# A change to a kernel

A Trainium2 kernel in raw Bass. Each change is traced through the code before it is run; then its result is given, and at the end why.

## The inputs

From the reference program:

~~~python
kernel_name = 'mk_flamingo_gated_d1_seqx_r4_825e32'
~~~

The reference program's inputs, by name, type and shape:

~~~text
x: float32 [4, 512, 512]
ctx_1024: float32 [4, 512, 256]
g_xattn: float32 [1]
g_ffn: float32 [1]
L0_xattn_Wq: float32 [128, 256]
L0_xattn_bq: float32 [128]
L0_xattn_Wk: float32 [128, 256]
L0_xattn_bk: float32 [128]
L0_ffn_W_up: float32 [2048, 512]
L0_ffn_W_gate: float32 [2048, 512]
L0_ffn_W_down: float32 [512, 2048]
~~~

## The kernel

This version passes the check below. Parts that the changes do not touch are left out, as marked.

~~~python
from contextlib import ExitStack
import concourse.bass as bass
from concourse import mybir
def gated_block_kernel(nc, x, xT, ctxT, wqkT, bqk, gates, wugT, wdT, x1_dram, out):
    F32, F16, BF16 = mybir.dt.float32, mybir.dt.float16, mybir.dt.bfloat16
    ALU, ACT, AX = mybir.AluOpType, mybir.ActivationFunctionType, mybir.AxisListType
    P = 128
    NB, ROWS, DM = x.shape
    NC = ctxT.shape[2]
    KD = DM // P
    NT = ROWS // P
    NE = wdT.shape[1]
    WCOLS = NE * KD * P
    NABS = 4
    ACOLS = WCOLS // NABS
    NU = NE // 2
    NN = 2 * NU
    UC = 2 * KD * P
    LN_EPS, Q_EPS = 1e-5, 1e-8
    NWARM = 8
    XS = 2.0 ** 8
    HS = 2.0 ** -3
    MAGIC = 1.5 * 2.0 ** 23
# ... lines 24 to 26 left out
    with stack:
        def sb(name, shape, dt=F32):
            return stack.enter_context(nc.sbuf_tensor(name, shape, dt))
        def sem(name):
            return stack.enter_context(nc.semaphore(name))
        x_sb = sb("x_sb", [P, NB * NT * DM])
# ... lines 33 to 39 left out
        t3_sb = sb("t3_sb", [P, 1024])[:, :]
# ... lines 41 to 44 left out
        NG = NB * NT
        small = sb("small", [P, 200])
        used = [0]
        def cut(n):
            used[0] += n
            return small[:, used[0] - n:used[0]]
        bqk_sb, gate_sb, tanh_sb, warm = (cut(2) for _ in range(4))
# ... lines 52 to 59 left out
        su, kap0, kap, c0, c1, c_out = (cut(1) for _ in range(6))
        at_sb = [sh[:, j * 2048:(j + 1) * 2048] for j in range(2)]
        ctx_sb, q_sb, k_sb = sh[:, 4096:5120], sh[:, 5120:5632], sh[:, 5632:6144]
# ... lines 63 to 65 left out
        t_d = x_sb[:, 2 * NT * DM:4 * NT * DM].bitcast(BF16)
# ... lines 67 to 69 left out
        pair = [stack.enter_context(nc.psum_tensor(f"pair{j}", [P, 1024], F32)) for j in range(4)]
        bank = [pair[j // 2][:, (j % 2) * 512:(j % 2 + 1) * 512] for j in range(8)]
        ps_q, ps_k = bank[0], bank[1]
        ps_e, ps_x = bank[2:4], bank[4:6]
        ps_pt, ps_x2t = bank[6], bank[7]
        ps_c = (pair[0], pair[3])
        ps_y, ps_z = pair[1], pair[2]
        d_bias, d_gate, d_out, d_spill = (sem(n) for n in ("d_bias", "d_gate", "d_out", "d_spill"))
# ... lines 78 to 80 left out
        d_x = [sem(f"d_x{b}") for b in range(NB)]
# ... lines 82 to 86 left out
        s_id, s_const, s_tanh, s_abs, s_red, s_thr, s_coef, s_tot, s_cf = (
            sem(n) for n in ("s_id", "s_const", "s_tanh", "s_abs", "s_red", "s_thr", "s_coef", "s_tot", "s_cf"))
        s_proj, s_e, s_pt, s_xm, s_x2t = (sem(n) for n in ("s_proj", "s_e", "s_pt", "s_xm", "s_x2t"))
        s_qk, s_exp, s_at, s_xf = (sem(n) for n in ("s_qk", "s_exp", "s_at", "s_xf"))
        s_max, s_rz, s_pn, s_bs, s_ln1, s_x1, s_ln2, s_x2n = (
            sem(n) for n in ("s_max", "s_rz", "s_pn", "s_bs", "s_ln1", "s_x1", "s_ln2", "s_x2n"))
        s_pool, s_r1, s_r2 = sem("s_pool"), sem("s_r1"), sem("s_r2")
        s_inv, s_round, s_tern, s_sum = (sem(n) for n in ("s_inv", "s_round", "s_tern", "s_sum"))
        s_beld, s_td, s_dround, s_tda = (sem(n) for n in ("s_beld", "s_td", "s_dround", "s_tda"))
        s_th, s_tl = sem("s_th"), sem("s_tl")
        s_t1, s_t2, s_t3, s_t4 = (sem(n) for n in ("s_t1", "s_t2", "s_t3", "s_t4"))
# ... lines 98 to 104 left out
        s_dt, s_ev, s_shift = sem("s_dt"), sem("s_ev"), sem("s_shift")
        A11, A12, A21, A22, S1, S2, S4, S3 = range(8)
        T_ORDER = ("B11", "B21", "B22", "T3", "T1", "T2", "T4")
        T_ORDER_B = ("B11", "B21", "T1", "B22", "T2", "T3", "T4")
        T_BLK = {"B11": 0, "B21": 1, "B22": 2, "T1": 3, "T2": 4, "T3": 5, "T4": 6}
        HSLOT = {"11": 0, "12": 1, "21": 2, "22": 3}
        LAST_D = NN - 4
        def t_done(n, blk):
            return T_ORDER.index(blk) + 1 if n < NU else 7 + T_ORDER_B.index(blk) + 1
        def x_tile(b, i):
            return x_sb[:, (b * NT + i) * DM:(b * NT + i + 1) * DM]
        def y_tile(b, i):
            return x_tile(b % 2, i)
        def xf_half(b, h):
            return xf[:, b * KD * ROWS + h * 1024:b * KD * ROWS + (h + 1) * 1024]
        def at_batch(b):
            return at_sb[b % 2].rearrange("p (k m) -> p k m", k=KD)
        def pt_bank(b, i):
            return ps_x2t if b == 0 and i % 2 else ps_pt
        def e_bank(b, i):
            return (ps_x if b == 0 and i >= 2 else ps_e)[i % 2]
        def p_rows(b, i):
            if b == 0 and i >= 2:
                return at_sb[1][:, (i % 2) * DM:(i % 2 + 1) * DM]
            return p_sb[i % 2]
        def xt_tile(i):
            return xt_flat[:, i * KD * P:(i + 1) * KD * P].rearrange("p (k t) -> p k t", k=KD)
        def w_unit(m, u):
            return w_sb[:, m * WCOLS + u * UC:m * WCOLS + (u + 1) * UC]
        def a_unit(m, u):
            return wbf[:, m, u * 2 * UC:u * 2 * UC + UC]
        def a_blk(u, a):
            return wbf[:, :, u * 2 * UC + a * 256:u * 2 * UC + (a + 1) * 256]
        def h_part(n, c, lo):
            o = (HSLOT[c] + 4 * lo) * 512
            return h_ring[n % 4][:, o:o + 512]
        def cb(n, c):
            return cbuf[c][n % len(cbuf[c])]
        def d_half_done(n, c):
            return n - 4 - n % 2 + (1 if c in ("12", "22") else 0) + 1
        def hold(eng, s, value):
            eng.wait_ge(s, value)
            eng.nop(nofuse=True)
        block = stack.enter_context(nc.Block())
        @block.sync
        def _(sp):
            def load_ctx(b):
                sp.wait_ge(s_proj, 2 * b)
                sp.dma_start(ctx_sb, ctxT[b].rearrange("p c r -> p (c r)")).then_inc(d_ctx[b], 16)
            def load_x(b):
                sp.dma_start(x_sb[:, b * NT * DM:(b + 1) * NT * DM].rearrange("p (i n) -> p i n", i=NT),
                             x[b].rearrange("(i p) n -> p i n", p=P)).then_inc(d_x[b], 16)
            def load_xt(b, i):
                if b > 0:
                    sp.wait_ge(s_xm, (b - 1) * NT + i + 1)
                sp.dma_start(xt_tile(i), xT[b, i]).then_inc(d_xt[i], 16)
            def load_ug(m, c):
                sp.dma_start(w_sb[:, m * WCOLS + c * ACOLS:m * WCOLS + (c + 1) * ACOLS],
                             wugT[m][:, c * ACOLS:(c + 1) * ACOLS]).then_inc(d_w[m][c], 16)
            def down_cols(c):
                return wdT.rearrange("p e n -> p (e n)")[:, c * ACOLS:(c + 1) * ACOLS]
            def load_down(c):
                if c >= 2:
                    sp.wait_ge(s_abs, 2 * NABS + c)
                sp.dma_start(xf[:, (2 if c == 0 else 3) * ACOLS:(3 if c == 0 else 4) * ACOLS],
                             down_cols(c)).then_inc(d_w[2][c], 16)
            for c in range(NC):
                sp.dma_start(ctx_sb[:, c * ROWS:(c + 1) * ROWS], ctxT[0][:, c]).then_inc(d_ctx0[c], 16)
            sp.dma_start(bqk_sb[:, :], bqk).then_inc(d_bias, 16)
            sp.dma_start(gate_sb[:, :], gates).then_inc(d_gate, 16)
            for i in range(NT):
                load_xt(0, i)
            load_x(0)
            load_ctx(1)
            load_ug(0, 0)
            load_x(1)
            load_ug(0, 1)
            load_ug(0, 2)
# ... lines 183 to 201 left out
            def spill(g):
                sp.wait_ge(s_x1, g + 1)
                sp.dma_start(x1_dram[g // NT - 2, g % NT], x_tile(g // NT, g % NT)).then_inc(d_spill, 16)
            def stage_down(c):
                if c == 0:
                    sp.wait_ge(s_xm, NG)
                elif c == 1:
                    sp.wait_ge(s_td, 4)
                else:
                    sp.wait_ge(s_tda, c - 1)
                sp.dma_start(xt_flat[:, :], down_cols(c)).then_inc(d_dw, 16)
            for g in range(8, NG - 2):
                spill(g)
# ... lines 215 to 219 left out
            def store(b, i):
                sp.wait_ge(s_ev, 24 + b * NT + i + 1)
                return sp.dma_start(out[b, i * P:(i + 1) * P, :], y_tile(b, i))
            for b in range(2):
                for i in range(NT):
                    store(b, i).then_inc(d_half[b], 16)
                sp.wait_ge(d_half[b], 16 * NT)
                sp.wait_ge(d_spill, 16 * 8)
                sp.dma_start(x_sb[:, b * NT * DM:(b + 1) * NT * DM].rearrange("p (i n) -> p i n", i=NT),
                             x1_dram[b].rearrange("i p n -> p i n")).then_inc(d_re[b], 16)
            for t in range(8):
                b, i = (3, t) if t < 4 else (2, t - 4)
                sp.wait_ge(s_ev, 4 * LAST_D + t + 1)
                sp.dma_start(out[b, i * P:(i + 1) * P, :], y_tile(b, i)).then_inc(d_out, 16)
            sp.wait_ge(d_out, 16 * 8)
        @block.gpsimd
        def _(pool):
            pool.memset(ident[:, :], 0.0).then_inc(s_id, 1)
# ... lines 238 to 246 left out
            coefs = [0]
            def step(ins):
                steps[0] += 1
                ins.then_inc(s_pool, 1)
                hold(pool, s_pool, steps[0])
            def coef(ins):
                coefs[0] += 1
                ins.then_inc(s_cf, 1)
                pool.wait_ge(s_cf, coefs[0])
            def rstd1(b, i):
                g = b * NT + i
                hold(pool, s_ln1, g + 1)
                step(pool.tensor_scalar(ve1[:, i:i + 1], mv1[:, i, 1:2], LN_EPS, 1.0, ALU.add, ALU.mult))
                step(pool.tensor_tensor(r1[:, i:i + 1], ve1[:, i:i + 1], mhalf, ALU.pow))
                step(pool.tensor_tensor(tr1[:, i:i + 1], r1[:, i:i + 1], tanh_sb[:, 0:1], ALU.mult))
                pool.tensor_scalar(km1[:, g:g + 1], mv1[:, i, 0:1], tr1[:, i:i + 1], -1.0, ALU.mult, ALU.mult)\
                    .then_inc(s_r1, 1)
            def rstd2(b, i):
                hold(pool, s_ln2, b * NT + i + 1)
                step(pool.tensor_scalar(ve2[:, i:i + 1], mv2[:, i, 1:2], LN_EPS, 1.0, ALU.add, ALU.mult))
                pool.tensor_tensor(r2[:, i:i + 1], ve2[:, i:i + 1], mhalf, ALU.pow).then_inc(s_r2, 1)
            def sum_1(u):
                hold(pool, s_tern, u + 1)
                pool.tensor_tensor(a_blk(u, S1), a_blk(u, A21), a_blk(u, A22), ALU.add).then_inc(s_sum, 1)
            def sum_2(u):
                hold(pool, s_sum, 4 * u + 1)
                pool.tensor_tensor(a_blk(u, S2), a_blk(u, S1), a_blk(u, A11), ALU.subtract).then_inc(s_sum, 1)
            def sums_43(u):
                hold(pool, s_sum, 4 * u + 2)
                pool.tensor_tensor(a_blk(u, S4), a_blk(u, A12), a_blk(u, S2), ALU.subtract).then_inc(s_sum, 1)
                pool.tensor_tensor(a_blk(u, S3), a_blk(u, A11), a_blk(u, A21), ALU.subtract).then_inc(s_sum, 1)
            pool.wait_ge(s_tanh, 1)
            pool.wait_ge(s_const, 5)
            rstd1(0, 0)
            rstd1(0, 1)
            for b in range(NB):
                for i in range(NT):
# ... lines 284 to 288 left out
                    if b == 2 and i == 0:
                        pool.wait_ge(s_red, 2)
                        coef(pool.tensor_scalar(kap0[:, :], scale[:, 0:1], XS / HS, 0.0, ALU.mult, ALU.add))
                        coef(pool.tensor_tensor(kap[:, :], kap0[:, :], mone[:, :], ALU.pow))
                        pool.tensor_scalar(su[:, :], scale[:, 0:1], 1.0 / XS, 0.0, ALU.mult, ALU.add).then_inc(s_coef, 1)
                    if b == 2 and i == 1:
                        sum_1(0)
                        sum_2(0)
                    if b == 2 and i == 2:
                        sums_43(0)
                    if b == 3 and i == 2:
                        sum_1(1)
# ... lines 301 to 308 left out
            coef(pool.tensor_scalar(c1[:, :], scale[:, 2:3], c0[:, :], 1.0 / HS, ALU.mult, ALU.mult))
            pool.tensor_tensor(c_out[:, :], c1[:, :], tanh_sb[:, 1:2], ALU.mult).then_inc(s_coef, 1)
            for u in range(3, NU):
                sum_1(u)
                sum_2(u)
                sums_43(u)
            hold(pool, s_xf, NG)
            hold(pool, s_tl, t_done(0, "T4"))
            pool.tensor_tensor(t3_sb, xf_half(3, 1), xf_half(3, 0), ALU.subtract).then_inc(s_t3, 1)
            hold(pool, s_t3, 2)
            pool.tensor_tensor(xf_half(3, 0), xf_half(3, 0), xf_half(2, 0), ALU.subtract).then_inc(s_t1, 1)
            hold(pool, s_t1, 2)
            hold(pool, s_tl, t_done(NU, "B11"))
            pool.tensor_tensor(xf_half(2, 0), t3_sb, xf_half(2, 0), ALU.add).then_inc(s_t2, 1)
            hold(pool, s_t2, 2)
            hold(pool, s_tl, t_done(NU, "B21"))
            pool.tensor_tensor(xf_half(2, 1), xf_half(2, 1), xf_half(2, 0), ALU.subtract).then_inc(s_t4, 1)
        @block.tensor
        def _(pe):
            def project(b, m):
                if m == 0:
                    pe.wait_ge(d_ctx[b], 16)
                for c in range(NC):
                    last = pe.matmul((ps_q, ps_k)[m], wqk[:, c, m, :], ctx_sb[:, c * ROWS:(c + 1) * ROWS],
                                     start=(c == 0), stop=(c == NC - 1))
                last.then_inc(s_proj, 1)
            def energy(b, i):
                if i == 0:
                    pe.wait_ge(s_qk, b * 2 + 2)
                if i >= 2 and b > 0:
                    pe.wait_ge(s_exp, b * NT + i - 1)
                pe.matmul(e_bank(b, i), q_sb[:, i * P:(i + 1) * P], k_sb, start=True, stop=True).then_inc(s_e, 1)
            def transpose_p(b, i):
                pe.wait_ge(s_pn, b * NT + i + 1)
                if b > 0:
                    pe.wait_ge(s_at, b * NT + i)
                elif i >= 2:
                    pe.wait_ge(s_at, i - 1)
                for k in range(KD):
                    cols = slice(k * P, (k + 1) * P)
                    last = pe.transpose(pt_bank(b, i)[:, cols], p_rows(b, i)[:, cols], ident[:, :])
                last.then_inc(s_pt, 1)
            def mix(b, i):
                if i == 0:
                    pe.wait_ge(s_at, b * NT + NT)
                pe.wait_ge(d_xt[i], (b + 1) * 16)
                if b * NT + i >= 2:
                    pe.wait_ge(s_x1, b * NT + i - 1)
                at = at_batch(b)
                for k in range(KD):
                    last = pe.matmul(ps_x[i % 2], xt_tile(i)[:, k, :], at[:, k, :],
                                     start=(k == 0), stop=(k == KD - 1))
                last.then_inc(s_xm, 1)
            def transpose_x(g):
                pe.wait_ge(s_x2n, g + 1)
                pe.wait_ge(s_xf, g)
                for k in range(KD):
                    last = pe.transpose(ps_x2t[:, k * P:(k + 1) * P], x2n[g % 2][:, k * P:(k + 1) * P], ident[:, :])
                last.then_inc(s_x2t, 1)
            def total(lo, hi, count, at):
                pe.wait_ge(s_abs, count)
                pe.matmul(at[:, 0:hi - lo], ones[:, :], wabs[:, lo:hi], start=True, stop=True).then_inc(s_tot, 1)
            pe.wait_ge(s_id, 2)
            pe.wait_ge(s_const, 5)
            for _ in range(NWARM):
                pe.matmul(ps_x2t[:, 0:P], ident[:, :], ident[:, :], start=True, stop=True)
            for c in range(NC):
                pe.wait_ge(d_qk[c], 16)
                pe.wait_ge(d_ctx0[c], 16)
                for m in range(2):
                    ins = pe.matmul((ps_q, ps_k)[m], wqk[:, c, m, :], ctx_sb[:, c * ROWS:(c + 1) * ROWS],
                                    start=(c == 0), stop=(c == NC - 1))
                    if c == NC - 1:
                        ins.then_inc(s_proj, 1)
            for i in range(NT):
                energy(0, i)
# ... lines 385 to 420 left out
            def product(n, j, dst, a, blk, start):
                u = n % NU
                if n % NU == 0:
                    pe.wait_ge(s_tl, t_done(n, blk))
                hi, lo = xb_hi[:, T_BLK[blk] * 1024:(T_BLK[blk] + 1) * 1024], xb_lo[:, T_BLK[blk] * 1024:(T_BLK[blk] + 1) * 1024]
                for m in range(2):
                    for k in range(2):
                        w = a_unit(m, u) if a < 4 else wbf[:, m, u * 2 * UC + UC:(u + 1) * 2 * UC]
                        o = (a % 4) * 256 + k * P
                        pe.matmul(dst[:, m * 512:(m + 1) * 512], w[:, o:o + P], hi[:, k * 512:(k + 1) * 512],
                                  start=start and k == 0, stop=False, skip_group_check=not start)
                        last = pe.matmul(dst[:, m * 512:(m + 1) * 512], w[:, o:o + P], lo[:, k * 512:(k + 1) * 512],
                                         start=False, stop=k == 1, skip_group_check=not start)
                last.then_inc(s_p[j], 1)
# ... lines 435 to 448 left out
            def product2(n):
                if n == 0:
                    pe.wait_ge(s_exp, NG)
                else:
                    pe.wait_ge(s_c["11"], n)
                product(n, 2, ps_y, A12, "B21", True)
            def product5(n):
                if n == 0:
                    pe.wait_ge(s_x1, NG)
                else:
                    pe.wait_ge(s_c["12"], n)
                if n < NU:
                    pe.wait_ge(s_sum, 4 * n + 1)
                product(n, 5, ps_z, S1, "T1", True)
            def product6(n):
                pe.wait_ge(s_cp1, n + 1)
                if n < NU:
                    pe.wait_ge(s_sum, 4 * n + 2)
                product(n, 6, ps_c[n % 2], S2, "T2", False)
            def product3(n):
                pe.wait_ge(s_cp5, n + 1)
                if n < NU:
                    pe.wait_ge(s_sum, 4 * n + 3)
                product(n, 3, ps_z, S4, "B22", False)
            def product7(n):
                pe.wait_ge(s_cu2, n + 1)
                if n < NU:
                    pe.wait_ge(s_sum, 4 * n + 4)
                product(n, 7, ps_c[n % 2], S3, "T3", False)
            def product4(n):
                pe.wait_ge(s_c["22"], n + 1)
                product(n, 4, ps_c[n % 2], A22, "T4", False)
            def expand(dst, units, b, i, first, last):
                for n in units:
                    for r in range(2):
                        c = ("11", "21")[r] if b % 2 == 0 else ("12", "22")[r]
                        pe.wait_ge(s_lo[c], n + 1)
                        e = 2 * (n % NU) + r
                        if e < 4:
                            pe.wait_ge(s_td, e + 1)
                        else:
                            pe.wait_ge(s_tda, e // 4)
                        for lo in range(2):
                            ins = pe.matmul(dst, h_part(n, c, lo)[:, i * P:(i + 1) * P], t_d[:, e * DM:(e + 1) * DM],
                                            start=first and n == units[0] and r == 0 and lo == 0,
                                            stop=last and n == units[-1] and r == 1 and lo == 1)
                if last:
                    ins.then_inc(s_dt, 1)
            def down_half(n):
                q, h = (n - 3) // 2, (n - 3) % 2
                for i in range(NT):
                    if i < 2:
                        pe.wait_ge(s_mul["21"], n)
                    else:
                        pe.wait_ge(s_ev, 4 * (n - 3) + i - 1)
                    expand(ps_c[(n - 1) % 2][:, (i % 2) * 512:(i % 2 + 1) * 512], (2 * q, 2 * q + 1), h, i, True, True)
            product1(0)
# ... lines 506 to 526 left out
            pe.wait_ge(s_mul["21"], n)
            pe.wait_ge(s_ev, 4 * LAST_D)
            expand(bank[0], ends, 0, 0, True, False)
            product4(n)
# ... lines 531 to 538 left out
            expand(bank[1], (n,), 0, 1, False, True)
            pe.wait_ge(s_mul["21"], NN)
            expand(bank[6], ends + (n,), 0, 2, True, True)
            expand(bank[7], ends + (n,), 0, 3, True, True)
        @block.scalar
        def _(act):
            def sum_abs(m, c):
                act.wait_ge(d_w[m][c], 16)
                if m < 2:
                    src = w_sb[:, m * WCOLS + c * ACOLS:m * WCOLS + (c + 1) * ACOLS]
                else:
                    src = xf[:, (2 if c == 0 else 3) * ACOLS:(3 if c == 0 else 4) * ACOLS]
                k = m * NABS + c
                if 2 <= k < 2 * NABS:
                    act.wait_ge(s_abs, k - 1)
                junk = src if m == 2 else (xb_hi, xb_lo)[k % 2][:, 5 * 1024:7 * 1024]
                act.activation(junk, src, ACT.Abs,
                               accum_out=wabs[:, m * NABS + c:m * NABS + c + 1]).then_inc(s_abs, 1)
            def bias_qk(b, m):
                if m == 0 and b > 0:
                    act.wait_ge(s_e, b * NT)
                act.wait_ge(s_proj, b * 2 + m + 1)
                act.activation((q_sb, k_sb)[m], (ps_q, ps_k)[m], ACT.Identity,
                               bias=bqk_sb[:, m:m + 1]).then_inc(s_qk, 1)
            def exp_row(b, i):
                if b > 0:
                    act.wait_ge(s_pt, b * NT + i - 1)
                act.wait_ge(s_max, b * NT + i + 1)
                act.activation(p_rows(b, i), e_bank(b, i), ACT.Exp, bias=nmax[:, i:i + 1],
                               accum_out=zsum[:, i:i + 1]).then_inc(s_exp, 1)
            def norm_p(b, i):
                act.wait_ge(s_rz, b * NT + i + 1)
                act.activation(p_rows(b, i), p_rows(b, i), ACT.Copy, scale=rz[:, i:i + 1]).then_inc(s_pn, 1)
            def copy_at(b, i):
                act.wait_ge(s_pt, b * NT + i + 1)
                act.activation(at_batch(b)[:, :, i * P:(i + 1) * P],
                               pt_bank(b, i).rearrange("p (k m) -> p k m", k=KD), ACT.Copy).then_inc(s_at, 1)
            def copy_x(g):
                b, i = g // NT, g % NT
                act.wait_ge(s_x2t, g + 1)
                act.activation(xf[:, b * KD * ROWS:(b + 1) * KD * ROWS].rearrange("p (k t) -> p k t", k=KD)
                               [:, :, i * P:(i + 1) * P],
                               ps_x2t.rearrange("p (k t) -> p k t", k=KD), ACT.Copy, scale=XS).then_inc(s_xf, 1)
            def round_unit(u):
                act.wait_ge(s_inv, 1)
                for m in range(2):
                    act.activation(w_unit(m, u), w_unit(m, u), ACT.Identity, bias=magic,
                                   scale=inv[:, m:m + 1]).then_inc(s_round, 1)
            def sign_unit(u):
                act.wait_ge(s_round, 2 * u + 2)
                act.activation(wbf[:, :, u * 2 * UC:u * 2 * UC + UC],
                               w_sb[:, :].rearrange("p (m c) -> p m c", m=2)[:, :, u * UC:(u + 1) * UC],
                               ACT.Sign, bias=nmagic).then_inc(s_tern, 1)
            def high_t(blk, src):
                k = T_BLK[blk]
                act.activation(xb_hi[:, k * 1024:(k + 1) * 1024], src, ACT.Copy).then_inc(s_th, 1)
            for c in range(NC):
                act.dma_start(wqk[:, c, :, :], wqkT[:, c]).then_inc(d_qk[c], 16)
            act.wait_ge(d_gate, 16)
            act.activation(tanh_sb[:, :], gate_sb[:, :], ACT.Tanh).then_inc(s_tanh, 1)
            act.wait_ge(d_bias, 16)
            bias_qk(0, 0)
            bias_qk(0, 1)
            for i in range(NT):
                exp_row(0, i)
            for i in range(NT - 1):
                copy_at(0, i)
            for b in range(NB):
                first, last = b == 0, b == NB - 1
                if not last:
                    bias_qk(b + 1, 0)
                copy_at(b, NT - 1)
                if last:
                    act.activation(warm[:, :], tanh_sb[:, :], ACT.Silu)
                else:
                    bias_qk(b + 1, 1)
                if first:
                    sum_abs(0, 0)
                    sum_abs(0, 1)
                elif not last:
                    copy_x(b * NT - 2)
                    if b == 1:
                        sum_abs(1, 0)
                        sum_abs(1, 1)
                    if b == 2:
                        round_unit(0)
                        sign_unit(0)
                for i in range(NT):
                    if not last and i == NT - 1:
                        copy_at(b + 1, NT - 2)
                        norm_p(b + 1, NT - 1)
                    if last:
# ... lines 631 to 638 left out
                        norm_p(b + 1, 1)
                    elif i < NT - 1:
                        copy_at(b + 1, i - 1)
                        exp_row(b + 1, i + 1)
                        copy_x(b * NT + i - 1)
                        if i == 1:
                            norm_p(b + 1, 2)
                    if first and i in (0, NT - 1):
                        sum_abs(0, 2 + (i > 0))
                    if b == 1:
# ... lines 649 to 651 left out
                        if i == 1:
                            act.wait_ge(s_xf, NT)
                            high_t("B11", xf_half(0, 0))
                        if i == 2:
                            high_t("B21", xf_half(0, 1))
                        if i == 3:
                            sum_abs(2, 0)
                            sum_abs(2, 1)
                    if b == 2:
                        if i == 0:
                            act.wait_ge(s_xf, 2 * NT)
                            high_t("B22", xf_half(1, 1))
                        if i == 1:
                            sum_abs(2, 2)
                        if i == 2:
                            act.wait_ge(s_abs, 2 * NABS)
                            act.wait_ge(s_t3, 1)
                            high_t("T3", t3_sb)
                            act.wait_ge(s_t1, 1)
                            high_t("T1", xf_half(1, 0))
                        if i == 3:
                            sum_abs(2, 3)
                    if last:
                        if i == 0:
                            act.wait_ge(s_t2, 1)
                            high_t("T2", xf_half(0, 0))
                            round_unit(1)
                        if i == 1:
                            act.wait_ge(s_t4, 1)
                            act.wait_ge(s_abs, 3 * NABS)
                            high_t("T4", xf_half(0, 1))
                            sign_unit(1)
# ... lines 684 to 687 left out
            def silu(n, c):
                if c == "21":
                    act.wait_ge(s_p[4], n + 1)
                    if n > 0:
                        act.wait_ge(s_lo["21"], n)
                    src = ps_c[n % 2][:, 0:512]
                else:
                    act.wait_ge(s_c[c], n + 1)
                    src = cb(n, c)[:, 0:512]
                if n == 0:
                    act.wait_ge(s_coef, 1)
                act.activation(cb(n, c)[:, 0:512], src, ACT.Silu, scale=su[:, :]).then_inc(s_silu[c], 1)
            def high_h(n, c):
                act.wait_ge(s_mul[c], n + 1)
                if n >= 4:
                    act.wait_ge(s_dt, 4 * d_half_done(n, c))
                act.activation(h_part(n, c, 0), cb(n, c)[:, 0:512], ACT.Copy).then_inc(s_hi[c], 1)
            def copy_1(n):
                act.wait_ge(s_p[1], n + 1)
                if n == 0:
                    act.wait_ge(s_tl, 7)
                else:
                    act.wait_ge(s_lo["11"], n)
                act.activation(cb(n, "11"), ps_c[n % 2][:, :], ACT.Copy).then_inc(s_cp1, 1)
            def copy_u2(n):
                act.wait_ge(s_p[6], n + 1)
                if n > 0:
                    act.wait_ge(s_lo["12"], n)
                act.activation(cb(n, "12"), ps_c[n % 2][:, :], ACT.Copy).then_inc(s_cu2, 1)
            def copy_5(n):
                act.wait_ge(s_p[5], n + 1)
                if n > 1:
                    act.wait_ge(s_lo["22"], n - 1)
                act.activation(cb(n, "22"), ps_z[:, :], ACT.Copy).then_inc(s_cp5, 1)
            def shift(b, i):
                act.wait_ge(s_ev, 4 * {0: 2, 1: 5, 2: 8, 3: 9}[b] + i + 1)
                act.activation(y_tile(b, i), y_tile(b, i), ACT.Identity, bias=km1[:, b * NT + i:b * NT + i + 1])\
                    .then_inc(s_shift, 1)
            def round_down(c):
                act.wait_ge(d_dw, 16 * (c + 1))
                act.wait_ge(s_inv, 2)
                act.activation(xt_flat[:, :], xt_flat[:, :], ACT.Identity, bias=magic, scale=inv[:, 2:3])\
                    .then_inc(s_dround, 1)
            def sign_down(c):
                act.wait_ge(s_dround, c)
                act.wait_ge(d_spill, 16 * 8)
                act.wait_ge(s_x2n, NG)
                act.activation(t_d[:, c * ACOLS:(c + 1) * ACOLS], xt_flat[:, :], ACT.Sign, bias=nmagic).then_inc(s_tda, 1)
            def high_b(n, blk, src):
                act.wait_ge(s_p[{"B11": 1, "B21": 2, "T1": 5, "T2": 6, "B22": 3, "T3": 7, "T4": 4}[blk]], NU)
                high_t(blk, src)
            copy_1(0)
# ... lines 740 to 743 left out
            for n in range(NN):
                down = n >= 3
                if n > 0:
                    silu(n - 1, "21")
                copy_u2(n)
                if n > 0:
                    high_h(n - 1, "21")
                high_h(n, "11")
                if n == 0:
# ... lines 753 to 770 left out
                if n == 7:
                    high_b(n, "B21", xf_half(2, 1))
                    act.wait_ge(s_t1, 2)
                    high_b(n, "T1", xf_half(3, 0))
                    high_b(n, "B22", xf_half(3, 1))
                    act.wait_ge(s_t2, 2)
                    high_b(n, "T2", xf_half(2, 0))
                if n == 8:
                    act.wait_ge(s_t3, 2)
                    high_b(n, "T3", t3_sb)
                    act.wait_ge(s_t4, 2)
# ... lines 782 to 797 left out
                if n == 6:
                    act.wait_ge(s_xf, NG)
                    high_b(n, "B11", xf_half(2, 0))
                    for i in range(NT):
                        shift(0, i)
                if n + 1 < NN:
                    silu(n + 1, "11")
                    copy_5(n + 1)
# ... lines 806 to 808 left out
        def _(dve):
            def row_max(b, i):
                dve.wait_ge(s_e, b * NT + i + 1)
                dve.tensor_reduce(nmax[:, i:i + 1], e_bank(b, i), AX.X, ALU.max, negate=True).then_inc(s_max, 1)
            def row_rsum(b, i):
                hold(dve, s_exp, b * NT + i + 1)
                dve.reciprocal(rz[:, i:i + 1], zsum[:, i:i + 1]).then_inc(s_rz, 1)
            marks = [0]
            def stats1(b, i):
                if i == 0:
                    hold(dve, d_x[b], 16)
                dve.bn_stats(st1[:, i, :], x_tile(b, i)).then_inc(s_bs, 1)
                marks[0] += 1
                return marks[0]
            def aggregate1(b, i, mark):
                hold(dve, s_bs, mark)
                dve.bn_aggr(mv1[:, i, :], st1[:, i, :]).then_inc(s_ln1, 1)
            def make_x1(b, i):
                hold(dve, s_r1, b * NT + i + 1)
                dve.wait_ge(s_xm, b * NT + i + 1)
                dve.scalar_tensor_tensor(x_tile(b, i), ps_x[i % 2], tr1[:, i:i + 1], x_tile(b, i),
                                         ALU.mult, ALU.add).then_inc(s_x1, 1)
            def stats2(b, i):
                hold(dve, s_x1, b * NT + i + 1)
                dve.bn_stats(st2[:, i, :], x_tile(b, i)).then_inc(s_bs, 1)
                marks[0] += 1
                return marks[0]
            def aggregate2(b, i, mark):
                hold(dve, s_bs, mark)
                dve.bn_aggr(mv2[:, i, :], st2[:, i, :]).then_inc(s_ln2, 1)
            def norm_x1(b, i):
                g = b * NT + i
                if g >= 2:
                    dve.wait_ge(s_x2t, g - 1)
                hold(dve, s_r2, g + 1)
                dve.tensor_scalar(x2n[g % 2], x_tile(b, i), mv2[:, i, 0:1], r2[:, i:i + 1],
                                  ALU.subtract, ALU.mult).then_inc(s_x2n, 1)
            def weight_scale(lo, hi, at, before):
                dve.wait_ge(s_tot, 1 if lo == 0 else 2)
                dve.tensor_reduce(wred[:, lo:hi], at[:, 0:(hi - lo) * NABS].rearrange("p (m c) -> p m c", m=hi - lo),
                                  AX.X, ALU.add).then_inc(s_red, 1)
                hold(dve, s_red, before + 1)
                dve.tensor_scalar(scale[:, lo:hi], wred[:, lo:hi], 1.0 / (P * WCOLS), Q_EPS, ALU.mult, ALU.add)\
                    .then_inc(s_red, 1)
                hold(dve, s_red, before + 2)
                dve.reciprocal(inv[:, lo:hi], scale[:, lo:hi]).then_inc(s_inv, 1)
                dve.tensor_scalar(thr[:, lo:hi], scale[:, lo:hi], 0.5, None, ALU.mult).then_inc(s_red, 1)
                dve.tensor_scalar(nthr[:, lo:hi], scale[:, lo:hi], -0.5, None, ALU.mult).then_inc(s_thr, 1)
            def low_t(n, blk, src):
                k = T_BLK[blk]
                cols = slice(k * 1024, (k + 1) * 1024)
                hold(dve, s_th, t_done(n, blk))
                dve.tensor_tensor(xb_lo[:, cols], src, xb_hi[:, cols], ALU.subtract).then_inc(s_tl, 1)
# ... lines 862 to 929 left out
            def add_11(n):
                dve.wait_ge(s_p[2], n + 1)
                hold(dve, s_cp1, n + 1)
                dve.tensor_tensor(cb(n, "11"), ps_y[:, :], cb(n, "11"), ALU.add).then_inc(s_c["11"], 1)
            def add_12(n):
                dve.wait_ge(s_p[3], n + 1)
                hold(dve, s_cu2, n + 1)
                dve.tensor_tensor(cb(n, "12"), ps_z[:, :], cb(n, "12"), ALU.add).then_inc(s_c["12"], 1)
            def add_22(n):
                dve.wait_ge(s_p[7], n + 1)
                hold(dve, s_cp5, n + 1)
                dve.tensor_tensor(cb(n, "22"), ps_c[n % 2][:, :], cb(n, "22"), ALU.add).then_inc(s_c["22"], 1)
            def make_h(n, c):
                hold(dve, s_silu[c], n + 1)
                gate = ps_c[n % 2][:, 512:1024] if c == "21" else cb(n, c)[:, 512:1024]
                dve.scalar_tensor_tensor(cb(n, c)[:, 0:512], cb(n, c)[:, 0:512], kap[:, :], gate,
                                         ALU.mult, ALU.mult).then_inc(s_mul[c], 1)
            def low_h(n, c):
                hold(dve, s_hi[c], n + 1)
                dve.tensor_tensor(h_part(n, c, 1), cb(n, c)[:, 0:512], h_part(n, c, 0), ALU.subtract)\
                    .then_inc(s_lo[c], 1)
            def ternary_down(e):
                if e == 0:
                    hold(dve, d_spill, 16 * 8)
                    hold(dve, s_thr, 2)
                    hold(dve, s_red, 6)
                    hold(dve, d_dw, 16)
                else:
                    hold(dve, s_td, e)
                part, tmp = xt_flat[:, e * DM:(e + 1) * DM], t_tmp
                dve.tensor_scalar(tmp, part, nthr[:, 2:3], None, ALU.is_lt).then_inc(s_beld, 1)
                hold(dve, s_beld, e + 1)
                dve.scalar_tensor_tensor(t_d[:, e * DM:(e + 1) * DM], part, thr[:, 2:3], tmp,
                                         ALU.is_gt, ALU.subtract).then_inc(s_td, 1)
            def evict(k, at, b, i):
                dve.wait_ge(s_dt, k + 1)
                if k == 0:
                    hold(dve, s_coef, 2)
                if 32 <= k < 40 and i == 0:
                    hold(dve, d_re[b % 2], 16)
                if 16 <= k < 20:
                    hold(dve, s_shift, k - 16 + 1)
                if 28 <= k < 32:
                    hold(dve, s_shift, k - 24 + 1)
                if 40 <= k < 48:
                    hold(dve, s_shift, k - 40 + 9)
                dve.scalar_tensor_tensor(y_tile(b, i), at, c_out[:, :], y_tile(b, i), ALU.mult, ALU.add)\
                    .then_inc(s_ev, 1)
            def evict_half(n, i):
                q, h = (n - 3) // 2, (n - 3) % 2
                evict(4 * (n - 3) + i, ps_c[(n - 1) % 2][:, (i % 2) * 512:(i % 2 + 1) * 512], h if q < 4 else 2 + h, i)
            add_11(0)
            for n in range(NN):
# ... lines 983 to 994 left out
                make_h(n, "12")
                if down:
                    evict_half(n, 1)
                    if n == 7:
                        low_t(NU, "B21", xf_half(2, 1))
                    if n == 8:
                        low_t(NU, "T3", t3_sb)
# ... lines 1002 to 1025 left out
                    ternary_down(3)
            make_h(NN - 1, "21")
            low_h(NN - 1, "21")
            for t in range(8):
                b, i = (3, t) if t < 4 else (2, t - 4)
                evict(4 * LAST_D + t, (bank[2:6] + [bank[0], bank[1], bank[6], bank[7]])[t], b, i)
def kernel(x, ctx_1024, g_xattn, g_ffn, L0_xattn_Wq, L0_xattn_bq, L0_xattn_Wk, L0_xattn_bk,
           L0_ffn_W_up, L0_ffn_W_gate, L0_ffn_W_down):
    import numpy as np
    import concourse.bacc as bacc
    from concourse.bass_utils import run_bass_kernel_spmd
    P = 128
    f = np.ascontiguousarray
    x, ctx = np.asarray(x), np.asarray(ctx_1024)
    NB, T, D = x.shape
    C = ctx.shape[2]
    E = L0_ffn_W_up.shape[0]
    def in_chunks(w):
        return np.asarray(w).reshape(E // P, P, D // P, P).transpose(3, 0, 2, 1).reshape(P, -1)
    wqk = np.stack([np.asarray(L0_xattn_Wq).T, np.asarray(L0_xattn_Wk).T], 1)
    arrays = {
        "x": f(x),
        "xT": f(x.reshape(NB, T // P, P, D // P, P).transpose(0, 1, 4, 3, 2)),
        "ctxT": f(ctx.reshape(NB, T, C // P, P).transpose(0, 3, 2, 1)),
        "wqkT": f(wqk.reshape(C // P, P, 2, P).transpose(1, 0, 2, 3)),
        "bqk": f(np.stack([np.asarray(L0_xattn_bq), np.asarray(L0_xattn_bk)], 1)),
        "gates": f(np.broadcast_to(np.stack([np.asarray(g_xattn)[0], np.asarray(g_ffn)[0]])[None, :], (P, 2))),
        "wugT": f(np.stack([in_chunks(L0_ffn_W_up), in_chunks(L0_ffn_W_gate)])),
        "wdT": f(np.asarray(L0_ffn_W_down).T.reshape(E // P, P, D).transpose(1, 0, 2)),
    }
    nc = bacc.Bacc("TRN2", target_bir_lowering=False, num_devices=1)
    aps = [nc.dram_tensor(f"in_{n}", a.shape, mybir.dt.from_np(a.dtype), kind="ExternalInput").ap()
           for n, a in arrays.items()]
    x1_dram = nc.dram_tensor("x1_dram", (2, T // P, P, D), mybir.dt.float32, kind="Internal").ap()
    out = nc.dram_tensor("out", (NB, T, D), mybir.dt.float32, kind="ExternalOutput").ap()
    gated_block_kernel(nc, *aps, x1_dram, out)
    r = run_bass_kernel_spmd(nc, [{f"in_{n}": a for n, a in arrays.items()}], core_ids=[0])
    return r.results[0]["out"]
~~~

## The check

Each version is built for the chip and then run in the instruction-level simulator with its race detector on. The run must end, and the outputs must be finite and agree with the reference within bounds. A version can fail by a data race, a semaphore race, a deadlock, NaN or inf, wrong values, a read of memory that it has not written, or a refusal by the build. The simulator fills memory that was never written with NaN and refuses most reads of bytes that still belong to an earlier tile.

## Change 1, to the kernel above

~~~diff
--- before.py
+++ after.py
@@ -88,6 +88,7 @@
             sem(n) for n in ("s_id", "s_const", "s_tanh", "s_abs", "s_red", "s_thr", "s_coef", "s_tot", "s_cf"))
         s_proj, s_e, s_pt, s_xm, s_x2t = (sem(n) for n in ("s_proj", "s_e", "s_pt", "s_xm", "s_x2t"))
         s_qk, s_exp, s_at, s_xf = (sem(n) for n in ("s_qk", "s_exp", "s_at", "s_xf"))
+        s_k0, s_q0 = sem("s_k0"), sem("s_q0")
         s_max, s_rz, s_pn, s_bs, s_ln1, s_x1, s_ln2, s_x2n = (
             sem(n) for n in ("s_max", "s_rz", "s_pn", "s_bs", "s_ln1", "s_x1", "s_ln2", "s_x2n"))
         s_pool, s_r1, s_r2 = sem("s_pool"), sem("s_r1"), sem("s_r2")
@@ -120,7 +121,7 @@
         def at_batch(b):
             return at_sb[b % 2].rearrange("p (k m) -> p k m", k=KD)
         def pt_bank(b, i):
-            return ps_x2t if b == 0 and i % 2 else ps_pt
+            return (ps_pt, ps_x2t, ps_e[0], ps_e[1])[i] if b == 0 else ps_pt
         def e_bank(b, i):
             return (ps_x if b == 0 and i >= 2 else ps_e)[i % 2]
         def p_rows(b, i):
@@ -151,9 +152,9 @@
             def load_ctx(b):
                 sp.wait_ge(s_proj, 2 * b)
                 sp.dma_start(ctx_sb, ctxT[b].rearrange("p c r -> p (c r)")).then_inc(d_ctx[b], 16)
-            def load_x(b):
-                sp.dma_start(x_sb[:, b * NT * DM:(b + 1) * NT * DM].rearrange("p (i n) -> p i n", i=NT),
-                             x[b].rearrange("(i p) n -> p i n", p=P)).then_inc(d_x[b], 16)
+            def load_x(b, lo=0, hi=NT):
+                sp.dma_start(x_sb[:, (b * NT + lo) * DM:(b * NT + hi) * DM].rearrange("p (i n) -> p i n", i=hi - lo),
+                             x[b, lo * P:hi * P].rearrange("(i p) n -> p i n", p=P)).then_inc(d_x[b], 16)
             def load_xt(b, i):
                 if b > 0:
                     sp.wait_ge(s_xm, (b - 1) * NT + i + 1)
@@ -174,8 +175,9 @@
             sp.dma_start(gate_sb[:, :], gates).then_inc(d_gate, 16)
             for i in range(NT):
                 load_xt(0, i)
-            load_x(0)
+            load_x(0, 0, 2)
             load_ctx(1)
+            load_x(0, 2, NT)
             load_ug(0, 0)
             load_x(1)
             load_ug(0, 1)
@@ -227,11 +229,15 @@
                 sp.wait_ge(d_spill, 16 * 8)
                 sp.dma_start(x_sb[:, b * NT * DM:(b + 1) * NT * DM].rearrange("p (i n) -> p i n", i=NT),
                              x1_dram[b].rearrange("i p n -> p i n")).then_inc(d_re[b], 16)
-            for t in range(8):
+            for t in range(7):
                 b, i = (3, t) if t < 4 else (2, t - 4)
                 sp.wait_ge(s_ev, 4 * LAST_D + t + 1)
                 sp.dma_start(out[b, i * P:(i + 1) * P, :], y_tile(b, i)).then_inc(d_out, 16)
-            sp.wait_ge(d_out, 16 * 8)
+            for h in range(2):
+                cols = slice(h * DM // 2, (h + 1) * DM // 2)
+                sp.wait_ge(s_ev, 4 * LAST_D + 8 + h)
+                sp.dma_start(out[2, 3 * P:4 * P, cols], y_tile(2, 3)[:, cols]).then_inc(d_out, 16)
+            sp.wait_ge(d_out, 16 * 9)
         @block.gpsimd
         def _(pool):
             pool.memset(ident[:, :], 0.0).then_inc(s_id, 1)
@@ -291,10 +297,10 @@
                         coef(pool.tensor_scalar(kap0[:, :], scale[:, 0:1], XS / HS, 0.0, ALU.mult, ALU.add))
                         coef(pool.tensor_tensor(kap[:, :], kap0[:, :], mone[:, :], ALU.pow))
                         pool.tensor_scalar(su[:, :], scale[:, 0:1], 1.0 / XS, 0.0, ALU.mult, ALU.add).then_inc(s_coef, 1)
-                    if b == 2 and i == 1:
+                    if b == 3 and i == 0:
                         sum_1(0)
                         sum_2(0)
-                    if b == 2 and i == 2:
+                    if b == 3 and i == 1:
                         sums_43(0)
                     if b == 3 and i == 2:
                         sum_1(1)
@@ -312,11 +318,6 @@
                 sum_1(u)
                 sum_2(u)
                 sums_43(u)
-            hold(pool, s_xf, NG)
-            hold(pool, s_tl, t_done(0, "T4"))
-            pool.tensor_tensor(t3_sb, xf_half(3, 1), xf_half(3, 0), ALU.subtract).then_inc(s_t3, 1)
-            hold(pool, s_t3, 2)
-            pool.tensor_tensor(xf_half(3, 0), xf_half(3, 0), xf_half(2, 0), ALU.subtract).then_inc(s_t1, 1)
             hold(pool, s_t1, 2)
             hold(pool, s_tl, t_done(NU, "B11"))
             pool.tensor_tensor(xf_half(2, 0), t3_sb, xf_half(2, 0), ALU.add).then_inc(s_t2, 1)
@@ -333,7 +334,12 @@
                                      start=(c == 0), stop=(c == NC - 1))
                 last.then_inc(s_proj, 1)
             def energy(b, i):
-                if i == 0:
+                if b == 0 and i == 0:
+                    pe.wait_ge(s_k0, 1)
+                    pe.wait_ge(s_q0, 1)
+                elif b == 0 and i == 1:
+                    pe.wait_ge(s_qk, 2)
+                elif i == 0:
                     pe.wait_ge(s_qk, b * 2 + 2)
                 if i >= 2 and b > 0:
                     pe.wait_ge(s_exp, b * NT + i - 1)
@@ -342,8 +348,6 @@
                 pe.wait_ge(s_pn, b * NT + i + 1)
                 if b > 0:
                     pe.wait_ge(s_at, b * NT + i)
-                elif i >= 2:
-                    pe.wait_ge(s_at, i - 1)
                 for k in range(KD):
                     cols = slice(k * P, (k + 1) * P)
                     last = pe.transpose(pt_bank(b, i)[:, cols], p_rows(b, i)[:, cols], ident[:, :])
@@ -375,7 +379,7 @@
             for c in range(NC):
                 pe.wait_ge(d_qk[c], 16)
                 pe.wait_ge(d_ctx0[c], 16)
-                for m in range(2):
+                for m in (1, 0):
                     ins = pe.matmul((ps_q, ps_k)[m], wqk[:, c, m, :], ctx_sb[:, c * ROWS:(c + 1) * ROWS],
                                     start=(c == 0), stop=(c == NC - 1))
                     if c == NC - 1:
@@ -478,7 +482,7 @@
             def product4(n):
                 pe.wait_ge(s_c["22"], n + 1)
                 product(n, 4, ps_c[n % 2], A22, "T4", False)
-            def expand(dst, units, b, i, first, last):
+            def expand(dst, units, b, i, first, last, lo_col=0, hi_col=DM):
                 for n in units:
                     for r in range(2):
                         c = ("11", "21")[r] if b % 2 == 0 else ("12", "22")[r]
@@ -489,7 +493,7 @@
                         else:
                             pe.wait_ge(s_tda, e // 4)
                         for lo in range(2):
-                            ins = pe.matmul(dst, h_part(n, c, lo)[:, i * P:(i + 1) * P], t_d[:, e * DM:(e + 1) * DM],
+                            ins = pe.matmul(dst, h_part(n, c, lo)[:, i * P:(i + 1) * P], t_d[:, e * DM + lo_col:e * DM + hi_col],
                                             start=first and n == units[0] and r == 0 and lo == 0,
                                             stop=last and n == units[-1] and r == 1 and lo == 1)
                 if last:
@@ -539,7 +543,9 @@
             expand(bank[1], (n,), 0, 1, False, True)
             pe.wait_ge(s_mul["21"], NN)
             expand(bank[6], ends + (n,), 0, 2, True, True)
-            expand(bank[7], ends + (n,), 0, 3, True, True)
+            expand(bank[7][:, 0:DM // 2], ends + (n,), 0, 3, True, True, 0, DM // 2)
+            pe.wait_ge(s_ev, 4 * LAST_D + 1)
+            expand(bank[2][:, 0:DM // 2], ends + (n,), 0, 3, True, True, DM // 2, DM)
         @block.scalar
         def _(act):
             def sum_abs(m, c):
@@ -597,20 +603,24 @@
             act.wait_ge(d_gate, 16)
             act.activation(tanh_sb[:, :], gate_sb[:, :], ACT.Tanh).then_inc(s_tanh, 1)
             act.wait_ge(d_bias, 16)
-            bias_qk(0, 0)
-            bias_qk(0, 1)
+            act.wait_ge(s_proj, 1)
+            act.activation(k_sb, ps_k, ACT.Identity, bias=bqk_sb[:, 1:2]).then_inc(s_k0, 1)
+            act.wait_ge(s_proj, 2)
+            act.activation(q_sb[:, 0:P], ps_q[:, 0:P], ACT.Identity, bias=bqk_sb[:, 0:1]).then_inc(s_q0, 1)
+            act.activation(q_sb[:, P:], ps_q[:, P:], ACT.Identity, bias=bqk_sb[:, 0:1]).then_inc(s_qk, 2)
             for i in range(NT):
                 exp_row(0, i)
             for i in range(NT - 1):
                 copy_at(0, i)
             for b in range(NB):
                 first, last = b == 0, b == NB - 1
-                if not last:
-                    bias_qk(b + 1, 0)
                 copy_at(b, NT - 1)
                 if last:
                     act.activation(warm[:, :], tanh_sb[:, :], ACT.Silu)
+                    sign_unit(0)
+                    sum_abs(2, 3)
                 else:
+                    bias_qk(b + 1, 0)
                     bias_qk(b + 1, 1)
                 if first:
                     sum_abs(0, 0)
@@ -621,10 +631,10 @@
                         sum_abs(1, 0)
                         sum_abs(1, 1)
                     if b == 2:
+                        high_t("B21", xf_half(0, 1))
                         round_unit(0)
-                        sign_unit(0)
                 for i in range(NT):
-                    if not last and i == NT - 1:
+                    if b < 2 and i == NT - 1:
                         copy_at(b + 1, NT - 2)
                         norm_p(b + 1, NT - 1)
                     if last:
@@ -639,8 +649,17 @@
                         norm_p(b + 1, 1)
                     elif i < NT - 1:
                         copy_at(b + 1, i - 1)
+                        if b == 2 and i == 2:
+                            act.wait_ge(s_abs, 2 * NABS)
+                            act.wait_ge(s_t3, 1)
+                            high_t("T3", t3_sb)
+                            act.wait_ge(s_t1, 1)
+                            high_t("T1", xf_half(1, 0))
                         exp_row(b + 1, i + 1)
                         copy_x(b * NT + i - 1)
+                        if b == 2 and i == 2:
+                            copy_at(b + 1, NT - 2)
+                            norm_p(b + 1, NT - 1)
                         if i == 1:
                             norm_p(b + 1, 2)
                     if first and i in (0, NT - 1):
@@ -652,8 +671,6 @@
                         if i == 1:
                             act.wait_ge(s_xf, NT)
                             high_t("B11", xf_half(0, 0))
-                        if i == 2:
-                            high_t("B21", xf_half(0, 1))
                         if i == 3:
                             sum_abs(2, 0)
                             sum_abs(2, 1)
@@ -663,14 +680,6 @@
                             high_t("B22", xf_half(1, 1))
                         if i == 1:
                             sum_abs(2, 2)
-                        if i == 2:
-                            act.wait_ge(s_abs, 2 * NABS)
-                            act.wait_ge(s_t3, 1)
-                            high_t("T3", t3_sb)
-                            act.wait_ge(s_t1, 1)
-                            high_t("T1", xf_half(1, 0))
-                        if i == 3:
-                            sum_abs(2, 3)
                     if last:
                         if i == 0:
                             act.wait_ge(s_t2, 1)
@@ -746,6 +755,9 @@
                 if n > 0:
                     silu(n - 1, "21")
                 copy_u2(n)
+                if n == 7:
+                    for i in range(NT):
+                        shift(0, i)
                 if n > 0:
                     high_h(n - 1, "21")
                 high_h(n, "11")
@@ -798,8 +810,6 @@
                 if n == 6:
                     act.wait_ge(s_xf, NG)
                     high_b(n, "B11", xf_half(2, 0))
-                    for i in range(NT):
-                        shift(0, i)
                 if n + 1 < NN:
                     silu(n + 1, "11")
                     copy_5(n + 1)
@@ -816,7 +826,7 @@
             marks = [0]
             def stats1(b, i):
                 if i == 0:
-                    hold(dve, d_x[b], 16)
+                    hold(dve, d_x[b], 32 if b == 0 else 16)
                 dve.bn_stats(st1[:, i, :], x_tile(b, i)).then_inc(s_bs, 1)
                 marks[0] += 1
                 return marks[0]
@@ -995,6 +1005,12 @@
                 make_h(n, "12")
                 if down:
                     evict_half(n, 1)
+                    if n == 3:
+                        hold(dve, s_xf, NG)
+                        dve.tensor_tensor(t3_sb, xf_half(3, 1), xf_half(3, 0), ALU.subtract).then_inc(s_t3, 1)
+                    if n == 4:
+                        hold(dve, s_t3, 2)
+                        dve.tensor_tensor(xf_half(3, 0), xf_half(3, 0), xf_half(2, 0), ALU.subtract).then_inc(s_t1, 1)
                     if n == 7:
                         low_t(NU, "B21", xf_half(2, 1))
                     if n == 8:
@@ -1026,9 +1042,14 @@
                     ternary_down(3)
             make_h(NN - 1, "21")
             low_h(NN - 1, "21")
-            for t in range(8):
+            for t in range(7):
                 b, i = (3, t) if t < 4 else (2, t - 4)
-                evict(4 * LAST_D + t, (bank[2:6] + [bank[0], bank[1], bank[6], bank[7]])[t], b, i)
+                evict(4 * LAST_D + t, (bank[2:6] + [bank[0], bank[1], bank[6]])[t], b, i)
+            for h in range(2):
+                cols = slice(h * DM // 2, (h + 1) * DM // 2)
+                dve.wait_ge(s_dt, 4 * LAST_D + 8 + h)
+                dve.scalar_tensor_tensor(y_tile(2, 3)[:, cols], bank[(7, 2)[h]][:, 0:DM // 2], c_out[:, :], y_tile(2, 3)[:, cols],
+                                         ALU.mult, ALU.add).then_inc(s_ev, 1)
 def kernel(x, ctx_1024, g_xattn, g_ffn, L0_xattn_Wq, L0_xattn_bq, L0_xattn_Wk, L0_xattn_bk,
            L0_ffn_W_up, L0_ffn_W_gate, L0_ffn_W_down):
     import numpy as np
~~~

### Trace

1. The diff in order.
   - It adds semaphores `s_k0`, `s_q0`.
   - `pt_bank(0, i)` becomes banks 6, 7, 2, 3.
   - `load_x(0)` is split around `load_ctx(1)`; the DVE wait on `d_x[0]` becomes 32.
   - The last store is in two halves, and `d_out` ends at 144.
   - Pool's unit-0 sums move from b=2 to b=3. The second `s_t3` and `s_t1` instructions move from Pool to DVE (n=3, n=4).
   - `energy(0, …)` waits change; `transpose_p(0, i>=2)` loses its `s_at` wait.
   - Projection order becomes k, q, and biases are split. `expand` takes columns, and the last tile uses banks 7 and 2.
   - On ACT, `bias_qk`, `sign_unit(0)`, `sum_abs(2, 3)`, `high_t` B21/T3/T1 and `shift(0, i)` move.

2. Sizes first. `evict_half` uses `h if q < 4 else 2 + h`, and `expand` takes units 2q and 2q+1, so q=0..3 covers units 0..7. That gives NU=8, NN=16, NE=16, LAST_D=12, KD=4, WCOLS=8192, ACOLS=2048. The last evictions are k=48..55.

3. Start of the projection. At the last chunk m=1 gives `s_proj`=1 and m=0 gives 2. ACT reads `ps_k` (bank 1) at 1 while PE may write bank 0, so the banks differ. K and the first 128 q columns signal `s_k0` and `s_q0`. `energy(0,0)` reads `q_sb[:, 0:128]` and all of k, and waits on both. `energy(0,1)` waits `s_qk`>=2, supplied by one increment of 2 after the remaining columns. Batch 1 adds 1+1, so the later threshold of 4 still agrees.

4. Is bank 2 or 3 still read when `transpose_p(0,2)` or `(0,3)` writes it? They wait `s_pn`>=3 and >=4, and normalization of row 2 needs the zsum of `exp_row(0,2)`, behind `exp_row(0,0)` and `exp_row(0,1)` on ACT. The Trainium skill's PSUM page states that ScalarE's queue is strict FIFO. Each exp had waited `s_max`, so the DVE reads are over too. All four destinations are distinct, hence the removed `s_at` wait guarded a bank reuse that is gone.

5. Does `energy(1,0)` overwrite bank 2 before `copy_at(0,2)` reads it? It waits `s_qk`>=4. ACT now issues copy_at 0,1,2, then `copy_at(0,3)`, then both biases. Previously `bias_qk(1,0)` stood before `copy_at(0,3)`, but the second bias already stood after it; the threshold 4 follows all copies. `energy(1,1)` on bank 3 comes later on PE. Bank 7 for `transpose_x(0)` needs x2n(0), therefore `mix(0,0)`, which waits `s_at`>=4. Ordered.

6. Split x load. The two DMAs cover tiles 0-1 and 2-3, and contribute 16 each. The only printed waiter uses 32, so a partial count cannot pass. `load_ctx(1)` waits `s_proj`>=2, whose inputs were queued earlier, so no cycle.

7. ACT's `high_t` order. `high_t` order is B11 (b=1), B21 (head of b=2), B22 (b=2, i=0), T3, T1 (i=2), T2, T4: `T_ORDER` holds. T3/T1 now precede `exp_row(3,3)` and `copy_x(9)`. Could the producer of `s_t3`=1 or `s_t1`=1 stand behind row 15's exp or tile 9's copy? That producer and the low_t placements are left out; the source needs `s_xf`>=8, complete at b=2, i=0. The printed lines close no cycle.

8. `copy_at(3,2)` and `norm_p(3,3)` move to the end of i=2. Nothing else on ACT stood between those places, and `norm_p(3,2)` was issued at i=1, so transpose 14 can run. `sum_abs(2,3)` moves after `copy_at(3,3)`. Its source is xf 6144:8192, batch 3, and `copy_x(12)` is later on ACT, behind ACT's wait for `s_abs`>=12 before T4, so the bytes are not yet reused. T4's wait for `s_abs`>=12 is after it. The PE `total` placement is left out; it would hang only if it preceded `transpose_p(3,3)`.

9. `sign_unit(0)` sits behind `copy_at(3,3)`, and Pool's `sum_1(0)` behind it at (3,0). `sums_43(0)` follows at i=1 and `sum_1(1)` at i=2, giving `s_sum` 1,2,3,4 before unit 1's increments. `sum_2(1)` must see 5, so the order of counts is kept. No ACT instruction before `sign_unit(0)` is shown to need a Pool result held behind those sums.

10. T3 and T1 for the second group. On DVE at n=3, `hold(dve, s_xf, NG)` precedes the read of xf batch 3. `transpose_x` uses bank 7, half of `ps_c[1]`, which n=1 needs, so the copies belong before n=3 and the hold is satisfiable. The removed `s_tl`>=7 wait protected `t3_sb` from `low_t(0,"T3")`, and the write is now on the same DVE queue as low_t. ACT's high T3 was complete when that low_t held `s_th`. At n=4 `hold(dve, s_t3, 2)` shows the old `xf_half(3,0)` was read before it is overwritten. Pool's T2 waits `s_t1`>=2, and ACT's B22 reads the untouched `xf_half(3,1)`.

11. `shift(0, i)`: waits are `s_ev` 9..12, reached at n=5. It now follows `copy_u2(7)`, while `evict(16+i)` at n=7 holds `s_shift` 1..4. Can `copy_u2(7)` depend on eviction 16? It needs `product6(7)`, which needs `s_cp1`=8 from the end of ACT n=6. A cycle could come from PE's `down_half(7)` before `product6(7)`, or from DVE's first eviction before a needed add or `low_h`; those calls are left out. No printed line gives such a dependency. Later `high_h(6,"21")` precedes no shift input.

12. The tail. Tile t=7 is k=55; `evict` holds `s_shift` only up to k=47, so the direct halves lose no needed wait, and `s_coef` was held at k=0. PE fills `bank[7][:, 0:256]` giving `s_dt`=56, then waits `s_ev`>=49, which is the eviction of bank 2 by t=0, and gives 57. DVE waits 56 and 57; PE needs only `s_ev` 49, so no loop. Bank 2's new group starts with `start=True` after its reader finished, and DVE is then on other banks.

13. The `t_d` slices are e*512+0:256 and 256:512, and match the output columns. `s_ev` goes 56, 57 and SP waits exactly `4*12+8+h`. Stores are 7+2=9, so `d_out`=144. Each DVE operation has one PSUM tensor input and one SBUF, which is legal.

14. Weighing: no certain fault is found. The riskiest new access is the transpose and copy in banks 2 and 3, closed by `s_pn` on entry and by `s_qk`>=4 after all copies on exit. The remaining doubt is a wait cycle through unprinted placements of `total`, the first T3/T1 and `down_half`. The forecast is a pass, with deadlock as the chief alternative.

Verdict before the run: it passes the check (chance of passing: 77 in 100).

### Result

The version passed the check. It also gave the right result on a Trainium2 chip.

## Why change 1 passed

A near version failed with a data race:

~~~text
PsumBankConflict: PSUM bank conflict (core 0): DVE READ(pair3) and the earlier PE WRITE(pair3) both use PSUM bank 7, partitions 0-31, and nothing orders them: the earlier instruction is PE instruction #1658 and engine DVE is only synchronized with PE instructions through #1642.
Prior Instruction I-3117 :  PE Matmult out=[dt.float32@pair3_set+768:[[1024, 128], [1, 256]]] in=[dt.bfloat16@x_sb_set+16128:[[16384, 128], [1, 256]], dt.float16@sh_set+15744:[[16384, 128], [1, 128]]] start_tensor_calc=False stop_tensor_calc=True tile_size=(128, 128) tile_position=(0, 0)  update:S[s_dt]++1
[cut]
~~~

From that version to this one:

~~~diff
--- before.py
+++ after.py
@@ -545,5 +545,6 @@
             expand(bank[6], ends + (n,), 0, 2, True, True)
             expand(bank[7][:, 0:DM // 2], ends + (n,), 0, 3, True, True, 0, DM // 2)
-            expand(bank[7][:, DM // 2:DM], ends + (n,), 0, 3, True, True, DM // 2, DM)
+            pe.wait_ge(s_ev, 4 * LAST_D + 1)
+            expand(bank[2][:, 0:DM // 2], ends + (n,), 0, 3, True, True, DM // 2, DM)
         @block.scalar
         def _(act):
@@ -1048,5 +1049,5 @@
                 cols = slice(h * DM // 2, (h + 1) * DM // 2)
                 dve.wait_ge(s_dt, 4 * LAST_D + 8 + h)
-                dve.scalar_tensor_tensor(y_tile(2, 3)[:, cols], bank[7][:, cols], c_out[:, :], y_tile(2, 3)[:, cols],
+                dve.scalar_tensor_tensor(y_tile(2, 3)[:, cols], bank[(7, 2)[h]][:, 0:DM // 2], c_out[:, :], y_tile(2, 3)[:, cols],
                                          ALU.mult, ALU.add).then_inc(s_ev, 1)
 def kernel(x, ctx_1024, g_xattn, g_ffn, L0_xattn_Wq, L0_xattn_bq, L0_xattn_Wk, L0_xattn_bk,
~~~

The easiest place to break is the halved last tile. PE computes columns 256:512 while DVE reads the finished first half. This version writes the second half to `bank[2][:, 0:DM // 2]`, so DVE's read of bank 7 meets no PE write there.

Bank 2 still holds tile t=0, the eviction with k=48. `pe.wait_ge(s_ev, 4 * LAST_D + 1)` waits for 49, which that eviction posts. DVE then takes the halves at `s_dt` 56 and 57, from banks 7 and 2.

The near version put both halves in bank 7. Its message names PE #1658, a write at `pair3_set+768` of 256 columns, which is bank 7 columns 256:512, against a DVE read of bank 7. DVE was synchronized only through #1642. The gap of 16 is one half-tile expansion: four units, two `r`, two `lo`. So `s_dt`>=56 covered the first half and nothing ordered the second against the read; that the read is h=0 is likely, since the message gives no DVE operand.

The rule is in the message and in the Trainium skill's PSUM page: engines must be kept apart by bank and quadrant, so disjoint columns do not help.

The trace in hindsight. The forecast was right, and step 12 decided it: the halves use different banks, and 49 frees bank 2.

Step 8 is false in "Nothing else on ACT stood between those places": in the old code `high_t("T3", t3_sb)`, `high_t("T1", xf_half(1, 0))` and their waits stood there.

Step 10 rests partly on "the same DVE queue". What orders the write behind low_t is the printed chain: `copy_1(0)` waits `s_tl`>=7, and `add_11(0)` holds `s_cp1`>=1 before the loop.

Step 11's "from the end of ACT n=6" is a guess, because the later `copy_1` calls are left out. Steps 7, 8 and 11 left open wait cycles through unprinted placements of the T3/T1 producers, `total` and `down_half`. The pass settles that none of them deadlocks.

To carry over. When an output tile is split by columns so that one half is evicted while TensorE computes the other, check that the halves lie in different PSUM banks, and that the second bank's earlier reader is waited for before the new write.
